# A change to a kernel

A Trainium2 kernel in raw Bass. Each change is traced through the code before it is run; then its result is given, and at the end why.

## The inputs

From the reference program:

~~~python
kernel_name = 'mk_xattn_ffn_d1_seqx_r8_f024b9'
~~~

The reference program's inputs, by name, type and shape:

~~~text
x: float32 [8, 256, 256]
ctx_512: float32 [8, 64, 64]
L0_xattn_Wq: float32 [256, 256]
L0_xattn_Wkv_expand: float32 [512, 64]
L0_xattn_Wout: float32 [256, 256]
L0_ffn_w1: float32 [1024, 256]
L0_ffn_g1: float32 [256]
L0_ffn_w2: float32 [1024, 256]
L0_ffn_g2: float32 [256]
L0_ffn_w3: float32 [256, 1024]
L0_ffn_g3: float32 [1024]
~~~

## The kernel

This version passes the check below. Parts that the changes do not touch are left out, as marked.

~~~python
import concourse.bass as bass
from concourse import mybir
from contextlib import ExitStack
fp32 = mybir.dt.float32
bf16 = mybir.dt.bfloat16
i16 = mybir.dt.int16
ALU = mybir.AluOpType
ACT = mybir.ActivationFunctionType
AX = mybir.AxisListType
P = 128
ROUND = 1.5 * 2.0 ** 23
INT_BIAS = 0x4080
MASKED = -1.0e36
CLIP = 1e-4
def need(engine, semaphore, value):
    if isinstance(value, int) and value <= 0:
        return
    engine.wait_ge(semaphore, value)
def build_program(nc, x_d, xT_d, ctxT_d, wqT_d, wkvT_d, woutT_d, w1T_d, g1_d, w2T_d, g2_d, w3T_d, g3_d, out_d):
    B, S, D = x_d.shape
    L, _, _, SK = ctxT_d.shape
    H = g3_d.shape[0]
    NH = 16
    HD = D // NH
    TB = S // P
    DC = D // P
    HC = H // P
    HPC = NH // DC
    PR = HPC // 2
    BD = TB * D
    NT = B * TB
    WN = H * D // P
    BLK = WN // P
    stack = ExitStack()
    with stack:
        def sb(name, shape, dt=fp32):
            return stack.enter_context(nc.sbuf_tensor(name, shape, dt))
        def bank(name, columns=512):
            return stack.enter_context(nc.psum_tensor(name, [P, columns], fp32))
        def sem(name):
            return stack.enter_context(nc.semaphore(name))
        x_sb = sb("x_sb", [P, NT * D])
        xT = sb("xT", [P, B, DC, S])
        w_in = sb("w_in", [P, 3 * WN])
        g12 = sb("g12", [P, 2, D])
        g3b = sb("g3b", [P, H])
        ident = sb("ident", [P, P])
        ident_h = sb("ident_h", [P, P], bf16)
        ones = sb("ones", [P, P])
# ... lines 50 to 64 stand in the diff
        ln_rstd = sb("ln_rstd", [P, NT])
        neg_half = sb("neg_half", [P, NT])
        ln_eps = sb("ln_eps", [P, NT])
        qT = sb("qT", [P, DC, S])
        row_max = sb("row_max", [P, TB, NH])
        probs = sb("probs", [P, TB, NH * SK])
        half_sum = sb("half_sum", [P, TB, NH, SK // 2])
        row_sum = sb("row_sum", [P, TB, NH])
        recip = sb("recip", [P, TB, NH])
        recip_w = sb("recip_w", [P, TB, D])
        probsT = sb("probsT", [P, 2 * PR, S])
        recipT = sb("recipT", [P, DC, S])
        attnT = sb("attnT", [P, DC, S])
# ... lines 78 to 85 left out
        wT = sb("wT", [P, 3 * WN], bf16)
        wide = bank("wide", 2048)
        bank4, bank5, bank6, bank7 = bank("bank4"), bank("bank5"), bank("bank6"), bank("bank7")
        halves = (bank6, bank7)
        down_banks, hT_banks = (bank4, bank7), (bank5, bank6)
        x0_in, x12_in, x_in, wq_ld, ctx_ld, wkv_ld, wout_ld, g_ld = map(sem, (
            "x0_in", "x12_in", "x_in", "wq_ld", "ctx_ld", "wkv_ld", "wout_ld", "g_ld"))
        xT0_in, xT12_in, xT_in = sem("xT0_in"), sem("xT12_in"), sem("xT_in")
# ... lines 94 to 107 stand in the diff
        abs_done, wsum_done, ws_ready, small_ready, inv_step, inv_ready = map(sem, (
            "abs_done", "wsum_done", "ws_ready", "small_ready", "inv_step", "inv_ready"))
        ln_in, ln_out, ath_steps, ath_ready = map(sem, ("ln_in", "ln_out", "ath_steps", "ath_ready"))
        tanh_ready = sem("tanh_ready")
        tern_ready = [sem(f"tern{i}_ready") for i in (1, 2, 3)]
        FIRST = 5
        def from_(b, first):
            return not isinstance(b, int) or b >= first
        def tokens_of(T):
            return FIRST + (T - 1) // 3, (T - 1) % 3
        def live(b):
            return not isinstance(b, int) or b < B
        def u_of(b):
            return u_other if b >= FIRST and (b - FIRST) % 2 == 0 else u
        def u_before(b):
            return b - 1 if b < FIRST else None if b == FIRST else b - 2
        xc = sb("xc", [P, TB, D])
        u = sb("u", [P, TB, 2, D])
        u_max = sb("u_max", [P, 2 * NT])
        fb_bn = sb("fb_bn", [P, TB, 6])
        fb_mv = sb("fb_mv", [P, TB, 2])
# ... lines 129 to 138 left out
        dq_x = sb("dq_x", [P, B * TB * 2])
        root_x = sb("root_x", [P, B * TB * 2])
        round_c = sb("round_c", [P, 2])
        q_x = sb("q_x", [P, TB, 2, D])
        xqT = sb("xqT", [P, B * TB, 2 * DC, P], bf16)
# ... lines 144 to 162 left out
        u_other = xT[:].rearrange("p b c s -> p (b c s)")[:, 0:TB * 2 * D].rearrange("p (t w d) -> p t w d", t=TB, w=2)
        q_last = probs
        hT_last = half_sum[:].rearrange("p t n k -> p (t n k)").bitcast(bf16).rearrange("p (t n k) -> p t n k", t=2, k=P)
        y = sb("y", [P, 2, D])
        b_bn, b_stats, xc_ready, u_ready, b_ve, b_a, u_max_ready = map(sem, (
            "b_bn", "b_stats", "xc_ready", "u_ready", "b_ve", "b_a", "u_max_ready"))
        fbb_ready, mx_ready, rmx_ready, qsx_ready, dqx_ready, rootx_ready, boundx_ready = map(sem, (
            "fbb_ready", "mx_ready", "rmx_ready", "qsx_ready", "dqx_ready", "rootx_ready", "boundx_ready"))
        qx_ready, xT_done, xqT_ready = map(sem, ("qx_ready", "xT_done", "xqT_ready"))
        up1_done, up2_done, gate_ready, hh_ready, sq_ready, c_ready, cm_ready = map(sem, (
            "up1_done", "up2_done", "gate_ready", "hh_ready", "sq_ready", "c_ready", "cm_ready"))
        bound_ready, w_down_ready, ms_ready, r_ready, rmh_ready, qsh_ready, dqh_ready = map(sem, (
            "bound_ready", "w_down_ready", "ms_ready", "r_ready", "rmh_ready", "qsh_ready", "dqh_ready"))
        qh_ready, hT_done, hT_ready, down_done, y_ready = map(sem, (
            "qh_ready", "hT_done", "hT_ready", "down_done", "y_ready"))
        stored = (sem("stored_even"), sem("stored_odd"))
        last_c_ready = sem("last_c_ready")
        hT_in = (sem("hT_in_even"), sem("hT_in_odd"))
        cast_ready, ql_ready, lastT_done, lastT_ready = map(sem, (
            "cast_ready", "ql_ready", "lastT_done", "lastT_ready"))
        LAST = NT - 2
# ... lines 184 to 194 left out
        def tile_cols(b, t, n=D):
            return bass.ds(b * BD + t * D, n)
        with nc.Block() as block:
            @block.sync
            def _(sp):
                def load_x(b0, n):
                    return sp.dma_start(
                        x_sb[:, b0 * BD:(b0 + n) * BD].rearrange("p (n d) -> p n d", d=D),
# ... lines 203 to 212 left out
                load_x(3, B - 3).then_inc(x_in, 16)
# ... lines 214 to 216 left out
                load_xT(3, B - 3).then_inc(xT_in, 16)
# ... lines 218 to 220 left out
                def store(T, t):
                    need(sp, y_ready, T + 1)
                    sp.dma_start(out_d.rearrange("b s d -> (b s) d")[bass.ds(T * P, P), :],
# ... lines 224 to 233 left out
                for t in range(TB):
                    sp.wait_ge(stored[t], 16 * B)
            @block.gpsimd
            def _(pool):
# ... lines 238 to 241 left out
                g.memset(key_half[:], 1.0).then_inc(ones_set, 1)
# ... lines 243 to 249 left out
                g.memset(round_c[:, 1:2], -float(INT_BIAS))
                g.memset(ones[:], 1.0).then_inc(const_set, 1)
# ... lines 252 to 254 left out
                g.affine_select(out=mask_h[:], in_=mask_h[:], compare_op=ALU.is_ge, fill=MASKED, base=0,
                                pattern=[[0, 2 * DC], [-1, SK]], channel_multiplier=1).then_inc(const_set, 1)
                g.affine_select(out=head_of[:], in_=head_of[:], compare_op=ALU.is_ge, fill=0.0, base=0,
                                pattern=[[-HD, HPC]], channel_multiplier=1).then_inc(ones_set, 1)
                g.affine_select(out=key_half[:, 0:1], in_=key_half[:, 0:1], compare_op=ALU.is_ge, fill=0.0,
                                base=SK - 1, pattern=[[0, 1]], channel_multiplier=-1)
                g.affine_select(out=key_half[:, 1:2], in_=key_half[:, 1:2], compare_op=ALU.is_ge, fill=0.0,
                                base=-SK, pattern=[[0, 1]], channel_multiplier=1)
                pool.wait_ge(ones_set, 5)
                g.affine_select(out=head_of[:], in_=head_of[:], compare_op=ALU.is_ge, fill=0.0, base=HD - 1,
                                pattern=[[HD, HPC]], channel_multiplier=-1).then_inc(const_set, 1)
                def row_scales(wave, b, n):
                    cols = slice(b * TB, (b + n) * TB)
                    pool.wait_ge(stats_done, b + n)
                    g.tensor_tensor(out=ln_ve[:, cols], in0=ln_mv[:, cols, 1], in1=ln_eps[:, cols],
                                    op=ALU.add).then_inc(ve_done, 1)
# ... lines 271 to 298 stand in the diff
                    instruction.then_inc(ath_steps, 1)
                    pool.wait_ge(ath_steps, ath_step[0])
                sq, poly, log, diff = (w_tmp[:, n, :] for n in range(4))
                def log_inputs():
                    pool.wait_ge(ws_ready, 1)
                    step(g.tensor_scalar(w_ln[:, 0, :], w_s[:], 1.0, None, ALU.add))
                    g.tensor_scalar(w_ln[:, 1, :], w_s[:], -1.0, 1.0, ALU.mult, ALU.add).then_inc(ln_in, 1)
                    step(g.tensor_tensor(out=sq, in0=w_s[:], in1=w_s[:], op=ALU.mult))
                def series(terms):
                    for n in terms:
                        if n == 11:
                            step(g.tensor_scalar(poly, sq, 2.0 / 13, 2.0 / 11, ALU.mult, ALU.add))
                            continue
                        step(g.tensor_tensor(out=poly, in0=poly, in1=sq, op=ALU.mult))
                        step(g.tensor_scalar(poly, poly, 2.0 / n, None, ALU.add))
                        if n == 1:
                            step(g.tensor_tensor(out=poly, in0=poly, in1=w_s[:], op=ALU.mult))
# ... lines 316 to 318 left out
                def log_branch():
                    pool.wait_ge(ln_out, 1)
                    pool.wait_ge(small_ready, 1)
                    step(g.tensor_tensor(out=log, in0=w_ln[:, 0, :], in1=w_ln[:, 1, :], op=ALU.subtract))
                    step(g.tensor_tensor(out=diff, in0=poly, in1=log, op=ALU.subtract))
                    step(g.tensor_tensor(out=diff, in0=diff, in1=w_small[:], op=ALU.mult))
                    step(g.tensor_tensor(out=diff, in0=log, in1=diff, op=ALU.add))
                    g.tensor_scalar(w_ath[:], diff, 0.5 / 127, None, ALU.mult).then_inc(ath_ready, 1)
                    pool.wait_ge(ath_ready, 1)
                    g.tensor_scalar(w_down[:], w_ath[:, 2:3], CLIP / 127, None, ALU.mult).then_inc(w_down_ready, 1)
                    g.tensor_scalar(w_least[:], w_ath[:, 2:3], CLIP, None, ALU.mult).then_inc(w_down_ready, 1)
                def half_sums(b):
                    for t in range(TB):
                        need(pool, sums_ready, TB * (b - 1) + t + 1)
                        need(pool, probs_ready, 2 * b + t + 1)
                        e = probs[:, t, :].rearrange("p (n h k) -> p n h k", h=2, k=SK // 2)
                        g.tensor_tensor(out=half_sum[:, t, :, :], in0=e[:, :, 0, :], in1=e[:, :, 1, :],
                                        op=ALU.add).then_inc(half_ready, 1)
                def factor(b):
                    need(pool, b_stats, b + 1)
                    g.tensor_tensor(out=fb_ve[:], in0=fb_mv[:, :, 1], in1=one_eps[:], op=ALU.mult).then_inc(b_ve, 1)
# ... lines 340 to 342 left out
                    g.tensor_tensor(out=fb_a[:, bass.ds(b * TB, TB)], in0=fb_ve[:], in1=neg_half[:, 0:TB],
                                    op=ALU.pow).then_inc(b_a, 1)
                    need(pool, b_a, b + 1)
                    g.tensor_tensor(out=fb_bound[:], in0=fb_a[:, bass.ds(b * TB, TB)], in1=over_clip[:],
                                    op=ALU.mult).then_inc(fbb_ready, 1)
                def token_scale(b):
# ... lines 349 to 351 left out
                    for t in range(TB):
                        last = g.tensor_scalar(qs_x[:, t, :], rm_x[:, t, :], 127.0, fb_bound[:, t:t + 1], ALU.mult, ALU.min)
                    last.then_inc(qsx_ready, 1)
                def scaled_tile(b, t):
                    need(pool, xc_ready, b + 1)
                    if u_before(b) is not None:
                        need(pool, qx_ready, 2 * u_before(b) + t + 1)
                    g.tensor_tensor(out=u_of(b)[:, t, :, :], in0=xc[:, t, :].unsqueeze(1).to_broadcast([P, 2, D]),
                                    in1=g12[:], op=ALU.mult).then_inc(u_ready, 1)
# ... lines 361 to 375 stand in the diff
                        scaled(j - 2)
                    if j == 2:
                        series((11, 9, 7, 5))
                    if j == 3:
                        series((3, 1))
                    if j == 4:
                        log_branch()
                    if live(j + 1):
                        half_sums(j + 1)
                def gained(T, t):
                    need(pool, hh_ready, T + 1)
                    need(pool, qh_ready, min(T - 1, LAST))
                    g.tensor_tensor(out=c_h[:, t, :], in0=hh[:, t, :], in1=g3b[:], op=ALU.mult).then_inc(c_ready, 1)
                def scales(T, t, b):
# ... lines 390 to 397 left out
                    g.tensor_tensor(out=bound_h[:, t, :], in0=r_h[:, now].to_broadcast([P, 2]), in1=bound_x[:, T, :],
                                    op=ALU.mult).then_inc(bound_ready, 1)
                def slot(T, t, b):
# ... lines 401 to 405 left out
                    if T > 0 and a < B:
                        if step_ < 2:
                            scaled_tile(a, step_)
                        else:
                            if a > FIRST:
                                factor(a)
                            token_scale(a)
                half_sums(0)
# ... lines 414 to 428 stand in the diff
            def _(pe):
                def transpose(out, in_, n=P):
                    return nc.tensor.matmul(out, in_, ident[0:n, 0:n], is_transpose=True, start=True, stop=True)
                pe.wait_ge(ident_set, 1)
                def values_of(b, bank_):
                    for n in range(2):
                        last = nc.tensor.matmul(bank_[:, n * D:(n + 1) * D], ctxT[:, b + n, :, :],
                                                wkvT[:, D:2 * D], start=True, stop=True)
                    last.then_inc(v_done, 1)
                def query(b):
                    need(pe, rT_ready, b - 2)
                    for oc in range(DC):
                        for kc in range(DC):
                            last = nc.tensor.matmul(bank5[:, oc * S:(oc + 1) * S], wqT[:, kc, oc * P:(oc + 1) * P],
                                                    xT[:].rearrange("p b c s -> p (b c s)")[:, bass.ds((b * DC + kc) * S, S)], start=(kc == 0), stop=(kc == DC - 1))
                    last.then_inc(q_done, 1)
                def mask(b):
                    need(pe, shifted, 2 * b)
                    for r in range(PR):
                        nc.tensor.matmul(wide[:, r * 512:r * 512 + 2 * P], ident_h[:], mask_h[:],
# ... lines 449 to 461 stand in the diff
                    need(pe, probs_ready, 2 * b + t + 1)
                    for g in range(2):
                        need(pe, pT_ready, 4 * b + 2 * t + g - 1)
                        for i in range(PR):
                            n = g * PR + i
                            last = transpose(halves[g][:, i * P:(i + 1) * P], probs[:, t, n * P:(n + 1) * P])
# ... lines 468 to 479 stand in the diff
                    need(pe, recip_wide, b + 1)
                    if live(b + 2):
                        need(pe, qT_ready, b + 3)
                    for c in range(DC):
                        for t in range(TB):
                            last = transpose(bank5[:, c * S + t * P:c * S + (t + 1) * P], recip_w[:, t, c * P:(c + 1) * P])
                    last.then_inc(rT_done, 1)
                def project(b):
                    need(pe, attnT_ready, b + 1)
                    for t in range(TB):
                        for c in range(DC):
                            last = nc.tensor.matmul(bank4[:, t * D:(t + 1) * D], attnT[:, c, t * P:(t + 1) * P],
                                                    woutT[:, c, :], start=(c == 0), stop=(c == DC - 1))
                    last.then_inc(wo_done, 1)
                def keep_warm(n):
                    for _ in range(n):
                        nc.tensor.matmul(wide[:, 1536:1536 + P], ones[:], ones[:], start=True, stop=True)
                pe.wait_ge(const_set, 1)
                keep_warm(8)
                pe.wait_ge(wq_ld, 16)
                for kc in range(DC):
                    last = nc.tensor.matmul(bank7[:, 0:D], ones[:], wqT[:, kc, :], start=(kc == 0), stop=(kc == DC - 1))
                last.then_inc(wq_summed, 1)
# ... lines 503 to 519 stand in the diff
                values_of(2, bank7)
                pe.wait_ge(v_set, 1)
                values_of(4, bank4)
                mask(1)
                def transposed(bank_, q, n):
                    return nc.tensor.matmul(bank_[:].bitcast(bf16)[:, n * P:(n + 1) * P], low_half(q), ident_h[:],
                                            is_transpose=True, start=True, stop=True)
                def tokens_T(b, bank_):
                    need(pe, xqT_ready, b)
                    for t in range(TB):
                        need(pe, qx_ready, 2 * b + t + 1)
                        for w in range(2):
                            for c in range(DC):
                                last = transposed(bank_, q_x[:, t, w, c * P:(c + 1) * P], (t * 2 + w) * DC + c)
                    last.then_inc(xT_done, 1)
                def weight_sum():
                    need(pe, bank4_free, 1)
                    pe.wait_ge(abs_done, 3)
                    nc.tensor.matmul(bank4[:, 0:3], ones[:], abs_sum[:], start=True, stop=True).then_inc(wsum_done, 1)
                def iteration(j):
                    if live(j + 1):
                        scores(j + 1)
                    if j == 0:
                        pe.wait_ge(v_set, 2)
# ... lines 544 to 546 left out
                    if from_(j, 1):
                        project(j - 1)
                    if from_(j, 3):
# ... lines 550 to 552 left out
                    if j == 0:
                        pe.wait_ge(v_set, 4)
                    if from_(j, 3):
                        need(pe, xqT_ready, j - 2)
                    if live(j + 2):
                        query(j + 2)
                    if live(j + 2):
# ... lines 560 to 570 left out
                for j in range(2, B - 1):
# ... lines 572 to 574 left out
                def xqT_cols(T, n):
                    return xqT[:].rearrange("p t n k -> p (t n k)")[:, bass.ds((T * 2 * DC + n) * P, P)]
                def up(T, t, b, w):
# ... lines 578 to 582 left out
                    w_cols = wT[:, w * WN:(w + 1) * WN].rearrange("p (c h) -> p c h", c=DC)
                    for n in range(H // 512):
                        for c in range(DC):
                            last = nc.tensor.matmul(wide[:, (w * 2 + n) * 512:(w * 2 + n + 1) * 512],
                                                    xqT_cols(T, w * DC + c), w_cols[:, c, n * 512:(n + 1) * 512],
                                                    start=(c == 0), stop=(c == DC - 1))
                    last.then_inc((up1_done, up2_done)[w], 1)
                def last_hidden_T(T, t):
                    need(pe, ql_ready, T + 1 - LAST)
                    for n in range(HC):
                        last = transposed(hT_banks[t], q_last[:, t, n * P:(n + 1) * P], n)
                    last.then_inc(lastT_done, 1)
                def down(T, t):
# ... lines 596 to 599 left out
                    if T == 0:
                        need(pe, bank4_free, B)
                    need(pe, y_ready, T - 1)
                    for n in range(HC):
                        last = nc.tensor.matmul(down_banks[t][:, 0:D], (hT if T < LAST else hT_last)[:, t, n, :],
                                                wT[:, 2 * WN + n * D:2 * WN + (n + 1) * D],
                                                start=(n == 0), stop=(n == HC - 1))
                    last.then_inc(down_done, 1)
                def slot(T, t, b):
# ... lines 609 to 620 left out
                    if step_ == 1 and a - 1 < B:
                        tokens_T(a - 1, hT_banks[a % 2])
                probs_T(7, 0)
                need(pe, shifted, 2 * B)
# ... lines 625 to 636 left out
            def _(act):
                a = nc.scalar
                def query_copy(b):
                    need(act, q_done, b + 1)
                    need(act, scores_done, b)
                    a.copy(qT[:].rearrange("p c s -> p (c s)"), bank5[:]).then_inc(qT_ready, 1)
                def probs_T_copy(b, t):
                    for g in range(2):
                        need(act, pT_done, 4 * b + 2 * t + g + 1)
                        a.copy(probsT[:, g * PR:(g + 1) * PR, t * P:(t + 1) * P],
                               halves[g][:].rearrange("p (n s) -> p n s", s=P)).then_inc(pT_ready, 1)
                def recip_widen(b):
                    need(act, recip_ready, b + 1)
                    a.copy(recip_w[:].rearrange("p t (n d) -> p (t n) d", d=HD),
                           recip[:].rearrange("p t n -> p (t n)").unsqueeze(2).to_broadcast(
                               [P, TB * NH, HD])).then_inc(recip_wide, 1)
                def recip_T_copy(b):
                    need(act, rT_done, b + 1)
                    a.copy(recipT[:].rearrange("p c s -> p (c s)"), bank5[:]).then_inc(rT_ready, 1)
                def exponentials(b, t):
                    need(act, shifted, 2 * b + t + 1)
                    a.activation(probs[:, t, :], probs[:, t, :], ACT.Exp,
                                 scale=ln_rstd[:, bass.ds(2 * b + t, 1)]).then_inc(probs_ready, 1)
                def abs_sums(i):
                    a.activation(wT[:, bass.ds(i * WN, WN)], w_in[:, bass.ds(i * WN, WN)], ACT.Abs,
                                 accum_out=abs_sum[:, bass.ds(i, 1)]).then_inc(abs_done, 1)
                def weight_sums(i):
                    act.wait_ge(w_ld[i], 16)
                    abs_sums(i)
                def weight_tanh(i):
                    a.activation(tern[i], w_in[:, bass.ds(i * WN, WN)], ACT.Tanh,
                                 scale=w_inv[:, bass.ds(i, 1)]).then_inc(tanh_ready, 1)
# ... lines 669 to 679 stand in the diff
                act.wait_ge(rstd_done, 1)
                exponentials(0, 0)
                values_copy(2, bank7)
                exponentials(0, 1)
                values_copy(4, bank4)
                def quantise(b):
                    need(act, u_ready, 2 * b + 2)
                    need(act, qsx_ready, b + 1)
                    need(act, xT_done, b)
                    for t in range(TB):
                        for w in range(2):
                            last = a.activation(q_x[:, t, w, :], u_of(b)[:, t, w, :], ACT.Identity,
                                                scale=qs_x[:, t, w:w + 1], bias=round_c[:, 0:1])
                        last.then_inc(qx_ready, 1)
                def tokens_T_copy(b, bank_):
                    need(act, xT_done, b + 1)
                    n = TB * 2 * DC * P
                    a.activation(xqT[:].rearrange("p t n k -> p (t n k)")[:, bass.ds(b * n, n)], bank_[:].bitcast(i16),
                                 ACT.Identity, bias=round_c[:, 1:2]).then_inc(xqT_ready, 1)
                def iteration(j):
                    if from_(j, 2):
                        recip_T_copy(j - 1)
                    if j < 5:
                        weight_tanh(j - 2)
                    if from_(j, 3):
# ... lines 705 to 707 left out
                    if from_(j, 3):
# ... lines 709 to 711 left out
                    query_copy(j + 2)
# ... lines 713 to 721 left out
                query_copy(2)
                recip_T_copy(0)
                weight_sums(1)
                recip_widen(1)
                probs_T_copy(1, 0)
                weight_sums(2)
                exponentials(2, 0)
                exponentials(2, 1)
                query_copy(3)
                probs_T_copy(1, 1)
# ... lines 732 to 745 stand in the diff
                def silu(T, t, b):
                    need(act, up1_done, T + 1)
                    need(act, dqx_ready, b + 1)
                    a.activation(gate[:, t, :], wide[:, 0:H], ACT.Silu,
                                 scale=dq_x[:, bass.ds(2 * T, 1)]).then_inc(gate_ready, 1)
                def square(T, t, b):
                    need(act, hh_ready, T + 1)
                    need(act, rootx_ready, b + 1)
                    a.activation(sq_junk[:, t, :], hh[:, t, :], ACT.Square, scale=root_x[:, bass.ds(2 * T + 1, 1)],
                                 accum_out=sum_sq[:, t:t + 1]).then_inc(sq_ready, 1)
                def quantise_hidden(T, t):
                    need(act, qsh_ready, T + 1)
                    need(act, hT_in[t], 16 * (T // 2))
                    a.activation(q_h[:, t, :], c_h[:, t, :], ACT.Copy, scale=qs_h[:, t:t + 1]).then_inc(qh_ready, 1)
# ... lines 760 to 763 left out
                def slot(T, t, b):
# ... lines 765 to 773 left out
                    if step_ == 0 and a - 1 < B:
                        quantise(a - 1)
                    if step_ == 1 and a - 1 < B:
# ... lines 777 to 795 left out
            def _(dve):
                v = nc.vector
                def measure(b):
                    for t in range(TB):
                        v.bn_stats(ln_bn[:, TB * b + t, :], x_sb[:, tile_cols(b, t)]).then_inc(bn_done, 1)
                    need(dve, bn_done, 2 * b + 2)
                def aggregate(b):
                    for t in range(TB):
                        last = v.bn_aggr(ln_mv[:, TB * b + t, :], ln_bn[:, TB * b + t, :])
                    last.then_inc(stats_done, 1)
                def by_head(ap, t):
                    return ap[:].rearrange("p (r t n k) -> p r t n k", r=PR, t=TB, k=SK)[:, :, t, :, :]
                def by_pair(ap):
                    return ap.rearrange("p (r n) -> p r n", r=PR)
                def maximum(b, t):
                    need(dve, scores_done, b + 1)
                    v.tensor_reduce(out=by_pair(row_max[:, t, :]), in_=by_head(wide, t), op=ALU.max,
                                    axis=AX.X).then_inc(max_ready, 1)
                def shift(b, t):
                    need(dve, max_ready, 2 * b + t + 1)
                    need(dve, pT_done, 4 * b - 2 + 2 * t if not isinstance(b, int) or b else 0)
                    v.tensor_tensor(probs[:, t, :].rearrange("p (r n k) -> p r n k", r=PR, k=SK), by_head(wide, t),
                                    by_pair(row_max[:, t, :]).unsqueeze(3).to_broadcast([P, PR, 2 * DC, SK]),
                                    ALU.subtract).then_inc(shifted, 1)
                def sums(b):
                    for t in range(TB):
                        need(dve, half_ready, TB * b + t + 1)
# ... lines 823 to 825 left out
                    need(dve, recip_wide, b)
                    v.reciprocal(recip[:], row_sum[:]).then_inc(recip_ready, 1)
                def divide(b):
                    need(dve, pv_done, b + 1)
                    need(dve, rT_ready, b + 1)
                    v.tensor_tensor(attnT[:].rearrange("p c s -> p (c s)"), bank4[:],
                                    recipT[:].rearrange("p c s -> p (c s)"), ALU.mult).then_inc(attnT_ready, 1)
                def residual(b):
                    need(dve, wo_done, b + 1)
                    cols = bass.ds(b * BD, BD)
                    v.tensor_tensor(x_sb[:, cols], bank4[:], x_sb[:, cols], ALU.add).then_inc(bank4_free, 1)
                dve.wait_ge(ident_set, 1)
                v.tensor_copy(ident_h[:], ident[:]).then_inc(cast_set, 1)
# ... lines 839 to 860 stand in the diff
                    need(dve, b_bn, 2 * b + 2)
                def aggregate_sum(b):
                    for t in range(TB):
                        last = v.bn_aggr(fb_mv[:, t, :], fb_bn[:, t, :])
                    last.then_inc(b_stats, 1)
                def centre(b):
                    need(dve, b_stats, b + 1)
                    for t in range(TB):
                        last = v.tensor_scalar(xc[:, t, :], x_sb[:, tile_cols(b, t)], fb_mv[:, t, 0:1], None,
                                               ALU.subtract)
                    last.then_inc(xc_ready, 1)
                def token_max(b):
                    need(dve, u_ready, 2 * b + 2)
                    v.tensor_reduce(out=u_max[:, bass.ds(b * 2 * TB, 2 * TB)].rearrange("p (t w) -> p t w", w=2), in_=u_of(b)[:, :, :, :],
                                    op=ALU.max, axis=AX.X, apply_absolute_value=True).then_inc(u_max_ready, 1)
                def token_recip(b):
                    need(dve, u_max_ready, b + 1)
                    need(dve, qsx_ready, b)
                    v.reciprocal(rm_x[:].rearrange("p t w -> p (t w)"),
                                 u_max[:, bass.ds(b * 2 * TB, 2 * TB)]).then_inc(rmx_ready, 1)
                def dequant(b, n):
# ... lines 882 to 884 left out
                    v.tensor_tensor(m_x[:, tiles, :], u_max[:, cols].rearrange("p (t w) -> p t w", w=2),
                                    fb_a[:, tiles].unsqueeze(2).to_broadcast([P, n * TB, 2]), ALU.mult).then_inc(mx_ready, n)
                    dve.wait_ge(mx_ready, b + n)
                    v.scalar_tensor_tensor(out=dq_x[:, cols].rearrange("p (t w) -> p t w", w=2), in0=m_x[:, tiles, :],
                                           scalar=CLIP, in1=w_ath[:, 0:2].unsqueeze(1).to_broadcast([P, n * TB, 2]),
                                           op0=ALU.max, op1=ALU.mult).then_inc(dqx_ready, n)
                    dve.wait_ge(dqx_ready, b + n)
                    v.tensor_scalar(root_x[:, cols], dq_x[:, cols], float(H) ** -0.5, None,
                                    ALU.mult).then_inc(rootx_ready, n)
                    v.tensor_scalar(bound_x[:, tiles, 0], dq_x[:, cols].rearrange("p (t w) -> p t w", w=2)[:, :, 1],
                                    127 / CLIP, None, ALU.mult).then_inc(boundx_ready, n)
                    dve.wait_ge(boundx_ready, 2 * b + n)
                    v.tensor_scalar(bound_x[:, tiles, 1], bound_x[:, tiles, 0], w_down[:], None,
                                    ALU.mult).then_inc(boundx_ready, n)
                def iteration(j):
                    front = from_(j, 2)
                    sums(j)
                    if from_(j, 1):
# ... lines 903 to 907 left out
                    if from_(j, 1):
# ... lines 909 to 911 left out
                        weight_scales()
                    if from_(j, 1):
                        measure_sum(j - 1)
                    if front:
                        token_max(j - 2)
                    if j == B - 2:
                        divide(j)
                    elif from_(j, 1):
# ... lines 920 to 926 stand in the diff
                    dve.wait_ge(wsum_done, 1)
                    v.tensor_scalar(w_s[:], bank4[:, 0:3], 1.0 / (H * D), None, ALU.mult).then_inc(ws_ready, 1)
                    dve.wait_ge(ws_ready, 1)
                    v.tensor_scalar(w_small[:], w_s[:], 0.25, None, ALU.is_lt).then_inc(small_ready, 1)
                    v.tensor_scalar(w_inv[:], w_s[:], 1e-8, None, ALU.add).then_inc(inv_step, 1)
                    dve.wait_ge(inv_step, 1)
                    v.reciprocal(w_inv[:], w_inv[:]).then_inc(inv_ready, 1)
                dve.wait_ge(x_in, 16)
                for b in (3, 4):
                    measure(b)
                    aggregate(b)
# ... lines 938 to 942 left out
                for b in range(5, B):
                    measure(b)
                    aggregate(b)
                for j in range(1, B - 2):
# ... lines 947 to 950 left out
                def gated(T, t):
                    need(dve, gate_ready, T + 1)
                    need(dve, up2_done, T + 1)
                    v.tensor_tensor(hh[:, t, :], gate[:, t, :], wide[:, H:2 * H], ALU.mult).then_inc(hh_ready, 1)
                def gained(T, t):
                    need(dve, hh_ready, T + 1)
                    need(dve, qh_ready, T - 1)
                    v.tensor_tensor(c_h[:, t, :], hh[:, t, :], g3b[:], ALU.mult).then_inc(last_c_ready, 1)
# ... lines 959 to 963 left out
                def quantise_last(T, t):
                    need(dve, qsh_ready, T + 1)
                    v.tensor_scalar(q_last[:, t, :], c_h[:, t, :], qs_h[:, t:t + 1], ROUND + INT_BIAS, ALU.mult,
# ... lines 967 to 977 left out
                def hidden_scale(T, t):
# ... lines 979 to 982 left out
                    v.tensor_scalar(qs_h[:, one], rm_h[:, one], 127.0, bound_h[:, t, 0:1], ALU.mult, ALU.min).then_inc(qsh_ready, 1)
                def hidden_worth(T, t):
                    one = slice(t, t + 1)
                    need(dve, y_ready, T - 3)
                    v.tensor_scalar(dq_h[:, T % 4:T % 4 + 1], c_max[:, one], bound_h[:, t, 1:2], w_least[:], ALU.mult,
                                    ALU.max).then_inc(dqh_ready, 1)
                def finish(T, t, b):
# ... lines 990 to 992 left out
                    v.scalar_tensor_tensor(out=y[:, t, :], in0=down_banks[t][:, 0:D], scalar=dq_h[:, T % 4:T % 4 + 1],
                                           in1=x_sb[:, bass.ds(T * D, D)], op0=ALU.mult,
                                           op1=ALU.add).then_inc(y_ready, 1)
                def slot(T, t, b):
# ... lines 997 to 1012 left out
                    if step_ == 2 and a < B:
                        token_max(a)
                        token_recip(a)
                    if step_ == 0 and FIRST + 1 < a < B:
# ... lines 1017 to 1025 left out
                    if step_ == 0 and FIRST + 1 < a < B:
                        need(dve, fbb_ready, a)
                        aggregate_sum(a)
                    if step_ == 0 and FIRST < a < B:
                        centre(a)
                    if step_ == 1 and a - 1 in (5, 7):
                        dequant(a - 2, 2)
                    if T == 1:
                        residual(7)
                sums(7)
                residual(6)
                gated(0, 0)
# ... lines 1038 to 1043 stand in the diff
def _layouts(x, ctx, wq, wkv, wout, w1, g1, w2, g2, w3, g3):
    import numpy as np
    def chunks(w):
        return w.T.reshape(w.shape[1] // P, P, w.shape[0]).transpose(1, 0, 2)
    def by_pair(w):
        return w.reshape(*w.shape[:-1], 4, 2, 32).swapaxes(-2, -3).reshape(w.shape)
    D = x.shape[2]
    wkvT = wkv.T
    return {
        "x": x,
        "xT": x.reshape(x.shape[0], x.shape[1], D // P, P).transpose(3, 0, 2, 1),
        "ctxT": np.repeat(ctx.transpose(2, 0, 1)[:, :, None, :], 2, axis=2),
        "wqT": by_pair(chunks(wq)),
        "wkvT": np.concatenate([by_pair(wkvT[:, :D]), wkvT[:, D:]], axis=1),
# ... lines 1058 to 1078 left out
~~~

## The check

Each version is built for the chip and then run in the instruction-level simulator with its race detector on. The run must end, and the outputs must be finite and agree with the reference within bounds. A version can fail by a data race, a semaphore race, a deadlock, NaN or inf, wrong values, a read of memory that it has not written, or a refusal by the build. The simulator fills memory that was never written with NaN and refuses most reads of bytes that still belong to an earlier tile.

## Change 1, to the kernel above

~~~diff
--- before.py
+++ after.py
@@ -50,15 +50,14 @@
         mask_h = sb("mask_h", [P, 2 * DC, SK], bf16)
         head_of = sb("head_of", [P, HPC])
         half_of = sb("half_of", [P, 2])
+        key_scale = sb("key_scale", [P, 2])
         key_half = sb("key_half", [P, 2])
         wqT = sb("wqT", [P, DC, D])
         woutT = sb("woutT", [P, DC, D])
         wkvT = sb("wkvT", [L, 2 * D])
         ctxT = sb("ctxT", [L, B, 2, SK])
-        kT = sb("kT", [P, DC, B * SK])
-        v_all = sb("v_all", [P, B, D])
-        k_pair = sb("k_pair", [P, DC, 2, SK])
-        v_pair = sb("v_pair", [P, 2 * PR, 2, HD])
+        k_pair = sb("k_pair", [P, DC, B, 2, SK])
+        v_pair = sb("v_pair", [P, B, 2 * PR, 2, HD])
         ln_bn = sb("ln_bn", [P, NT, 6])
         ln_mv = sb("ln_mv", [P, NT, 2])
         ln_ve = sb("ln_ve", [P, NT])
@@ -94,14 +93,17 @@
         w_ld = [sem(f"w{i}_ld") for i in (1, 2, 3)]
         ones_set, const_set, ident_set, cast_set = map(sem, (
             "ones_set", "const_set", "ident_set", "cast_set"))
-        wq_summed, wq_centred, kT_done, kT_set, v_done, v_set = map(sem, (
-            "wq_summed", "wq_centred", "kT_done", "kT_set", "v_done", "v_set"))
+        wq_summed, wq_centred, kT_done, v_done, v_set = map(sem, (
+            "wq_summed", "wq_centred", "kT_done", "v_done", "v_set"))
+        k_set = (sem("k0_set"), sem("k1_set"))
+        key_banks = (bank6, bank4)
         bn_done, stats_done, ve_done, rstd_done = map(sem, (
             "bn_done", "stats_done", "ve_done", "rstd_done"))
-        q_done, qT_ready, kp_ready, vp_ready = map(sem, ("q_done", "qT_ready", "kp_ready", "vp_ready"))
+        q_done, qT_ready = map(sem, ("q_done", "qT_ready"))
         scores_done, max_ready, shifted, probs_ready, sums_ready, recip_ready = map(sem, (
             "scores_done", "max_ready", "shifted", "probs_ready", "sums_ready", "recip_ready"))
-        recip_wide, half_of_set, half_ready = sem("recip_wide"), sem("half_of_set"), sem("half_ready")
+        recip_wide, half_of_set, key_scale_set, half_ready = map(sem, (
+            "recip_wide", "half_of_set", "key_scale_set", "half_ready"))
         pT_done, pT_ready, pv_done, rT_done, rT_ready, attnT_ready = map(sem, (
             "pT_done", "pT_ready", "pv_done", "rT_done", "rT_ready", "attnT_ready"))
         wo_done, bank4_free = sem("wo_done"), sem("bank4_free")
@@ -271,28 +273,9 @@
                     pool.wait_ge(ve_done, wave)
                     g.tensor_tensor(out=ln_rstd[:, cols], in0=ln_ve[:, cols], in1=neg_half[:, cols],
                                     op=ALU.pow).then_inc(rstd_done, 1)
-                def keys(b):
-                    need(pool, scores_done, b)
-                    g.tensor_tensor(
-                        out=k_pair[:], in0=kT[:, :, bass.ds(b * SK, SK)].unsqueeze(2).to_broadcast([P, DC, 2, SK]),
-                        in1=half_of[:].unsqueeze(1).unsqueeze(3).to_broadcast([P, DC, 2, SK]),
-                        op=ALU.mult).then_inc(kp_ready, 1)
-                def values(b):
-                    need(pool, pv_done, b)
-                    v = v_all[:].rearrange("p b d -> p (b d)")[:, bass.ds(b * D, D)]
-                    g.tensor_tensor(
-                        out=v_pair[:], in0=v.rearrange("p (n h d) -> p n h d", h=2, d=HD),
-                        in1=key_half[:].unsqueeze(1).unsqueeze(3).to_broadcast([P, 2 * PR, 2, HD]),
-                        op=ALU.mult).then_inc(vp_ready, 1)
                 pool.wait_ge(const_set, 3)
                 row_scales(1, 0, 1)
-                pool.wait_ge(kT_set, 2)
-                pool.wait_ge(half_of_set, 1)
-                keys(0)
                 row_scales(2, 1, 2)
-                keys(1)
-                pool.wait_ge(v_set, 1)
-                values(0)
                 ath_step = [0]
                 def step(instruction):
                     ath_step[0] += 1
@@ -361,15 +344,18 @@
                 def scaled(b):
                     for t in range(TB):
                         scaled_tile(b, t)
+                def pool_centre(b):
+                    need(pool, b_stats, b + 1)
+                    for t in range(TB):
+                        last = g.tensor_scalar(xc[:, t, :], x_sb[:, tile_cols(b, t)], fb_mv[:, t, 0:1], None,
+                                               ALU.subtract)
+                    last.then_inc(xc_ready, 1)
                 def iteration(j):
                     if from_(j, 3):
                         token_scale(j - 3)
-                    if from_(j, 1):
-                        values(j)
                     if from_(j, 2):
                         factor(j - 2)
-                    if live(j + 2):
-                        keys(j + 2)
+                        pool_centre(j - 2)
                     if 0 <= j - 4 < 3:
                         ternary(j - 4)
                     if from_(j, 2):
@@ -414,15 +400,14 @@
                 row_scales(3, 3, 2)
                 iteration(0)
                 row_scales(4, 5, B - 5)
-                pool.wait_ge(v_set, 4)
                 pool.wait_ge(g_ld, 48)
                 iteration(1)
                 log_inputs()
                 for j in range(2, B - 1):
                     iteration(j)
                 token_scale(4)
-                values(7)
                 factor(5)
+                pool_centre(5)
                 slot(0, 0, 0)
                 schedule(slot)
             @block.tensor
@@ -449,13 +434,12 @@
                                          start=True, stop=True)
                 def scores(b):
                     need(pe, qT_ready, b + 1)
-                    need(pe, kp_ready, b + 1)
                     for t in range(TB):
                         for c in range(DC):
                             for r in range(PR):
                                 rows, at = slice(32 * r, 32 * r + 32), r * 512 + (t * DC + c) * P
                                 last = nc.tensor.matmul(wide[:, at:at + P], qT[rows, c, t * P:(t + 1) * P],
-                                                        k_pair[rows, c, :, :], start=(t == 1), stop=True,
+                                                        k_pair[rows, c, b, :, :], start=(t == 1), stop=True,
                                                         skip_group_check=True)
                     last.then_inc(scores_done, 1)
                 def probs_T(b, t):
@@ -468,12 +452,12 @@
                         last.then_inc(pT_done, 1)
                 def weigh(b):
                     need(pe, pT_ready, 4 * b + 4)
-                    need(pe, vp_ready, b + 1)
+                    need(pe, v_set, min(b // 2 + 1, 4))
                     need(pe, bank4_free, b)
                     for c in range(DC):
                         for r in range(PR):
                             last = nc.tensor.matmul(bank4[32 * r:32 * r + 32, c * S:(c + 1) * S],
-                                                    v_pair[:, c * PR + r, :, :], probsT[:, c * PR + r, :],
+                                                    v_pair[:, b, c * PR + r, :, :], probsT[:, c * PR + r, :],
                                                     start=True, stop=True)
                     last.then_inc(pv_done, 1)
                 def recip_T(b):
@@ -503,17 +487,20 @@
                 pe.wait_ge(ctx_ld, 16)
                 pe.wait_ge(wkv_ld, 16)
                 for c in range(DC):
-                    last = nc.tensor.matmul(wide[:, (2 + c) * 512:(3 + c) * 512], wkvT[:, c * P:(c + 1) * P],
+                    last = nc.tensor.matmul(key_banks[c][:], wkvT[:, c * P:(c + 1) * P],
                                             ctxT[:, :, 0, :], start=True, stop=True)
                 last.then_inc(kT_done, 1)
                 pe.wait_ge(xT0_in, 16)
                 pe.wait_ge(wq_centred, 1)
                 query(0)
-                pe.wait_ge(kT_set, 2)
+                for c in range(DC):
+                    pe.wait_ge(k_set[c], 1)
                 pe.wait_ge(cast_set, 1)
                 pe.wait_ge(const_set, 3)
                 mask(0)
                 scores(0)
+                for c in range(DC):
+                    pe.wait_ge(k_set[c], 2)
                 pe.wait_ge(xT12_in, 16)
                 query(1)
                 values_of(0, bank4)
@@ -669,11 +656,24 @@
                 act.dma_start(wqT[:], wqT_d).then_inc(wq_ld, 16)
                 act.dma_start(wkvT[:], wkvT_d).then_inc(wkv_ld, 16)
                 act.wait_ge(kT_done, 1)
-                a.activation(kT[:, 1, :], wide[:, 1536:2048], ACT.Copy, scale=float(HD) ** -0.5).then_inc(kT_set, 1)
+                act.wait_ge(key_scale_set, 1)
+                def keys_copy(b, n):
+                    for h in range(2):
+                        last = a.activation(k_pair[:, 1, b:b + n, h, :],
+                                            key_banks[1][:, b * SK:(b + n) * SK].rearrange("p (b k) -> p b k", k=SK),
+                                            ACT.Copy, scale=key_scale[:, h:h + 1])
+                    last.then_inc(k_set[1], 1)
                 def values_copy(b, bank_):
                     act.wait_ge(v_done, b // 2 + 1)
-                    a.copy(v_all[:, b:b + 2, :].rearrange("p b d -> p (b d)"), bank_[:]).then_inc(v_set, 1)
+                    for h in range(2):
+                        last = a.activation(v_pair[:, b:b + 2, :, h, :].rearrange("p b n d -> p (b n) d"),
+                                            bank_[:].rearrange("p (n h d) -> p n h d", h=2, d=HD)[:, :, h, :],
+                                            ACT.Copy, scale=key_half[:, h:h + 1])
+                    last.then_inc(v_set, 1)
+                keys_copy(0, 2)
                 query_copy(0)
+                keys_copy(2, B - 2)
+                act.wait_ge(const_set, 3)
                 query_copy(1)
                 values_copy(0, bank4)
                 act.wait_ge(const_set, 3)
@@ -732,14 +732,14 @@
                 recip_T_copy(1)
                 act.wait_ge(ln_in, 1)
                 a.activation(w_ln[:], w_ln[:], ACT.Ln).then_inc(ln_out, 1)
+                act.wait_ge(inv_ready, 1)
+                weight_tanh(0)
                 recip_widen(2)
                 probs_T_copy(2, 0)
-                act.wait_ge(inv_ready, 1)
-                weight_tanh(0)
                 act.wait_ge(rstd_done, 4)
                 exponentials(3, 0)
+                query_copy(4)
                 exponentials(3, 1)
-                query_copy(4)
                 probs_T_copy(2, 1)
                 for j in range(3, B - 2):
                     iteration(j)
@@ -839,22 +839,33 @@
                 dve.wait_ge(const_set, 3)
                 v.tensor_reduce(out=half_of[:], in_=head_of[:].rearrange("p (r h) -> p h r", h=2), op=ALU.add,
                                 axis=AX.X).then_inc(half_of_set, 1)
+                dve.wait_ge(half_of_set, 1)
+                v.tensor_scalar(key_scale[:], half_of[:], float(HD) ** -0.5, None, ALU.mult).then_inc(key_scale_set, 1)
                 dve.wait_ge(wq_summed, 1)
                 v.scalar_tensor_tensor(out=wqT[:], in0=bank7[:, 0:D].unsqueeze(1).to_broadcast([P, DC, D]),
                                        scalar=-1.0 / D, in1=wqT[:], op0=ALU.mult, op1=ALU.add).then_inc(wq_centred, 1)
                 dve.wait_ge(kT_done, 1)
-                v.tensor_scalar(kT[:, 0, :], wide[:, 1024:1536], float(HD) ** -0.5, None, ALU.mult).then_inc(kT_set, 1)
+                dve.wait_ge(key_scale_set, 1)
+                def keys(b, n):
+                    for h in range(2):
+                        last = v.tensor_scalar(k_pair[:, 0, b:b + n, h, :],
+                                               key_banks[0][:, b * SK:(b + n) * SK].rearrange("p (b k) -> p b k", k=SK),
+                                               key_scale[:, h:h + 1], None, ALU.mult)
+                    last.then_inc(k_set[0], 1)
+                keys(0, 2)
                 dve.wait_ge(x0_in, 16)
                 measure(0)
                 aggregate(0)
+                keys(2, B - 2)
                 dve.wait_ge(x12_in, 16)
-                for b in (1, 2):
-                    measure(b)
-                    aggregate(b)
+                measure(1)
                 maximum(0, 0)
                 maximum(0, 1)
                 shift(0, 0)
                 shift(0, 1)
+                aggregate(1)
+                measure(2)
+                aggregate(2)
                 def measure_sum(b):
                     for t in range(TB):
                         v.bn_stats(fb_bn[:, t, :], x_sb[:, tile_cols(b, t)]).then_inc(b_bn, 1)
@@ -920,7 +931,6 @@
                         need(dve, b_bn, 2)
                     if from_(j, 1):
                         aggregate_sum(j - 1)
-                        centre(j - 1)
                     if front:
                         token_recip(j - 2)
                 def weight_scales():
@@ -1038,6 +1048,7 @@
                 need(dve, bank4_free, FIRST + 2)
                 measure_sum(FIRST + 1)
                 need(dve, fbb_ready, FIRST + 1)
+                need(dve, xc_ready, FIRST + 1)
                 aggregate_sum(FIRST + 1)
                 divide(7)
                 schedule(slot)
~~~

### Trace

**Step 1. Hunks in order.**
- Buffers: `kT` and `v_all` go. `k_pair` becomes [P, DC, B, 2, SK], `v_pair` becomes [P, B, 2*PR, 2, HD], and `key_scale` [P, 2] is new.
- Semaphores: `kT_set`, `kp_ready`, `vp_ready` go; `k_set` (two) and `key_scale_set` arrive; `key_banks = (bank6, bank4)`.
- Pool: `keys`, `values` and their waits go; `pool_centre` is added in `iteration` and once for b=5.
- PE: `scores` and `weigh` index b and wait differently; keys go to bank6/bank4; `k_set` waits 1 then 2.
- ACT: `keys_copy`, a masked `values_copy`, a `const_set` wait; `weight_tanh(0)` and `query_copy(4)` move earlier.
- DVE: `key_scale`, `keys(0,2)`, `keys(2,B-2)`; aggregates move; `centre(j-1)` goes; a `xc_ready` wait is added.

**Step 2. Shapes and space.** `bank_` rearranged has 512 columns for two batches, so D=256, DC=2, HD=16, PR=4. Score tiles are P=128 columns with 2*SK, so SK=64; keys fill 512 columns, so B=8. Removed bytes per partition: 4096+8192+1024+1024=14336. Added: 8192+8192+8=16392. Growth is 2056 bytes; the total cannot be formed because declarations are left out.

`key_banks[c][:]` is [P,512], one full bank. `v_pair[:, b:b+2, :, h, :]` has strides 256 for b and 32 for n; 8*32=256, so `(b n)` merges to 16 rows of 16. The input `(n h d)` at one h is also [P,16,16]. `k_pair[..., b:b+n, h, :]` is [P,n,64], as is its source. The shapes agree.

**Step 3. Key values.** `half_of[p,h]` is 1 where p//16 has parity h. `key_scale` is that times 1/4. The old path scaled by 1/4 and then multiplied by `half_of`, so the products are equal. `key_scale` waits `half_of_set`, and both readers wait `key_scale_set` 1. VectorE and ScalarE may read PSUM, and all outputs are in SBUF. ACT.Copy with a [P,1] scale is the form `quantise_hidden` uses.

**Step 4. Banks 6 and 4.** PE writes both, then increments `kT_done`. DVE reads bank6 and ACT reads bank4, while PE goes to bank5 in `query(0)` and to `wide` in `mask(0)` and `scores(0)`. Could PE overwrite unread keys for b=2..7? `values_of(0, bank4)` follows `pe.wait_ge(k_set[c], 2)` for both c, and every `probs_T` into bank6 is later in the same program. The Trainium skill's PSUM page makes even two readers in one bank and quadrant a collision; here each bank has a single reader. Bank7, read for `wq_centred`, is rewritten only after the PE waits on it.

**Step 5. Start-up, deadlock question.** DVE: `keys(0,2)` gives `k_set[0]`=1. ACT: `keys_copy(0,2)` gives `k_set[1]`=1, then `query_copy(0)` gives `qT_ready`=1. PE runs `scores(0)`, then waits for 2. ACT's second copy follows without PE help; DVE's needs only `x0_in` and `bn_done` 2. DVE then does `measure(1)` (`bn_done` 4) and `maximum(0,0)` on `scores_done` 1. `aggregate(1)` after `shift(0,1)` only delays Pool's `row_scales(2,1,2)`, whose `stats_done` 3 is produced with no Pool dependency. No cycle appears.

**Step 6. `key_half` moved to ACT.** The two selects on `key_half` carry no increment. The later `head_of` select does: `.then_inc(const_set, 1)`, the third counted. It is a later Pool instruction; each Q7 core takes its share in order, and completion requires all eight cores, so its increment covers the selects. ACT has `wait_ge(const_set, 3)` before `values_copy(0, bank4)`.

**Step 7. Values on PE.** `weigh(b)` waits `v_set` 1,1,2,2,...,4 for b=0..7, matching copies of 0,2,4,6. Does `weigh(0)` clobber bank4 holding values of 4? `iteration(0)` has `pe.wait_ge(v_set, 4)`. The position of `weigh` is left out, but that wait is unchanged. `v_pair` now has a slot for each b, so the old `pv_done` guard has nothing to protect; likewise `scores_done` for `k_pair`.

**Step 8. `pool_centre` and `fb_mv`.** Pool now reads `fb_mv[:, t, 0:1]` after `factor(b)` has incremented `fbb_ready`. May DVE's `aggregate_sum(b+1)` overwrite it too early? In DVE `iteration(j)`, before `aggregate_sum(j-1)`, `token_max(j-2)` does `need(dve, u_ready, 2*(j-2)+2)`. At j=2 that is `u_ready` 2, produced by `scaled(0)` behind `pool_centre(0)`. At j=4 it is 6, behind `pool_centre(2)`. At j=6 it is 10, behind `pool_centre(4)`. j=1 has no earlier reader. Next, `aggregate_sum(6)` must follow `pool_centre(5)`; `u_ready` 12 comes later in the slots, and the new `need(dve, xc_ready, FIRST + 1)`, value 6, closes that. For batch 7 the centre of 6 is DVE's own; Pool's `scaled_tile(6)` waits `xc_ready` 7 before `factor(6)`, so `fbb_ready` 7 covers both that centre and `factor(6)`.

**Step 9. `xc`, `x_sb` and `xc_ready`.** Pool's `xc` writes for b wait `b_stats` b+1, which DVE raises after `token_max(b-1)` has waited `u_ready` 2b, so Pool's own reads for b-1 are over. Its consumer waits `xc_ready` b+1. `x_sb` of b was finished by `residual(b)`, read by `measure_sum`, then `b_stats` b+1. Pool supplies increments 1..6 and DVE 7 and 8. Can DVE's increment stand in for Pool's? DVE has already waited for 6, so no. `centre(6)` writes `xc` after `token_max(5)` needs `u_ready` 12, so Pool's reads for 5 are over. `pool_centre(5)` needs `b_stats` 6, from DVE's sixth iteration, which does not wait for the sixth centre; no cycle. A [P,1] scalar in a Pool tensor_scalar already occurs in `token_scale`.

**Step 10. ACT moves.** `weight_tanh(0)` waits `inv_ready`. ACT has just waited `ln_in`, which implies `ws_ready`; from there DVE reaches `inv_ready` with no outside wait. The definition of `tern` is left out, so an alias cannot be judged.

`query_copy(4)` needs `q_done` 5 and `scores_done` 4. `exponentials(3,1)` needs `shifted` 8, hence `pT_done` 12, the end of `probs_T(2,1)`. Could `query(4)` wait on that exponential? Its printed wait is `rT_ready` 2, met by `recip_T_copy(1)` earlier on ACT; `project(1)` before it needs batch 1 only. `scores(3)` opens that PE iteration, so `qT` is free.

**Step 11. Waits lost with Pool's blocks.** `u_other` overlays `xT` of early batches, once behind `scores_done` through `keys`. It is written in slots after `b_stats` 6, which follows `residual(5)`, `wo_done` and PE's early queries. Still ordered. No printed line uses a removed name.

**Step 12. Weighing.** No fault was found in the printed lines. The riskiest new access is Pool's read of `fb_mv`, closed by `token_max`'s `u_ready` wait inside iterations and by `need(dve, xc_ready, FIRST + 1)` at the tail. What remains open is hidden aliases of `tern` and the space total. The forecast is that the version passes.

Verdict before the run: it passes the check (chance of passing: 84 in 100).

### Result

The version passed the check.

## Why change 1 passed

A near version failed with a semaphore race:

~~~text
SemaphoreRace: PE (I-640) waits for semaphore $121 k_set >= 2, which can be met by DVE (I-2079) (incremented it to 1), Activation (I-1672) (incremented it to 2) and also by Activation (I-1672) (incremented it to 2), Activation (I-1676) (incremented it to 4): on hardware the wait may pass after either.
~~~

From that version to this one (the hunks that bear on the fault; one other is left out):

~~~diff
--- before.py
+++ after.py
@@ -94,6 +94,8 @@
         ones_set, const_set, ident_set, cast_set = map(sem, (
             "ones_set", "const_set", "ident_set", "cast_set"))
-        wq_summed, wq_centred, kT_done, k_set, v_done, v_set = map(sem, (
-            "wq_summed", "wq_centred", "kT_done", "k_set", "v_done", "v_set"))
+        wq_summed, wq_centred, kT_done, v_done, v_set = map(sem, (
+            "wq_summed", "wq_centred", "kT_done", "v_done", "v_set"))
+        k_set = (sem("k0_set"), sem("k1_set"))
+        key_banks = (bank6, bank4)
         bn_done, stats_done, ve_done, rstd_done = map(sem, (
             "bn_done", "stats_done", "ve_done", "rstd_done"))
@@ -492,10 +494,12 @@
                 pe.wait_ge(wq_centred, 1)
                 query(0)
-                pe.wait_ge(k_set, 2)
+                for c in range(DC):
+                    pe.wait_ge(k_set[c], 1)
                 pe.wait_ge(cast_set, 1)
                 pe.wait_ge(const_set, 3)
                 mask(0)
                 scores(0)
-                pe.wait_ge(k_set, 4)
+                for c in range(DC):
+                    pe.wait_ge(k_set[c], 2)
                 pe.wait_ge(xT12_in, 16)
                 query(1)
@@ -657,7 +661,7 @@
                     for h in range(2):
                         last = a.activation(k_pair[:, 1, b:b + n, h, :],
-                                            wide[:, 1536 + b * SK:1536 + (b + n) * SK].rearrange("p (b k) -> p b k", k=SK),
+                                            key_banks[1][:, b * SK:(b + n) * SK].rearrange("p (b k) -> p b k", k=SK),
                                             ACT.Copy, scale=key_scale[:, h:h + 1])
-                    last.then_inc(k_set, 1)
+                    last.then_inc(k_set[1], 1)
                 def values_copy(b, bank_):
                     act.wait_ge(v_done, b // 2 + 1)
@@ -846,7 +850,7 @@
                     for h in range(2):
                         last = v.tensor_scalar(k_pair[:, 0, b:b + n, h, :],
-                                               wide[:, 1024 + b * SK:1024 + (b + n) * SK].rearrange("p (b k) -> p b k", k=SK),
+                                               key_banks[0][:, b * SK:(b + n) * SK].rearrange("p (b k) -> p b k", k=SK),
                                                key_scale[:, h:h + 1], None, ALU.mult)
-                    last.then_inc(k_set, 1)
+                    last.then_inc(k_set[0], 1)
                 keys(0, 2)
                 dve.wait_ge(x0_in, 16)
@@ -1045,4 +1049,5 @@
                 measure_sum(FIRST + 1)
                 need(dve, fbb_ready, FIRST + 1)
+                need(dve, xc_ready, FIRST + 1)
                 aggregate_sum(FIRST + 1)
                 divide(7)
~~~

The easiest place to break is the handover of `k_pair` to PE, because DVE writes chunk 0 and ACT writes chunk 1, in two instalments each. `pe.wait_ge(k_set[c], 1)` before `scores(0)`, and later `pe.wait_ge(k_set[c], 2)`, keep it right. In `k_set = (sem("k0_set"), sem("k1_set"))` the first is raised only by DVE's `keys` and the second only by ACT's `keys_copy`. A count of 1 therefore means that engine's batches 0 and 1 are written.

The near version had one `k_set`, raised by both engines, and `pe.wait_ge(k_set, 2)`. The message names two ways to meet it: DVE (I-2079) with Activation (I-1672), or Activation (I-1672) with Activation (I-1676). The second leaves chunk 0 possibly unwritten when `scores(0)` reads it. The fault in the message is that Activation (I-1676), which the wait did not count on, is ordered neither after the wait nor after DVE (I-2079), which it did count on.

`xc_ready` also has two raisers, Pool for batches 0 to 5 and DVE for 6 and 7. There `need(dve, xc_ready, FIRST + 1)` makes DVE wait for Pool's six before adding its own. Whether the near version, which lacks that line, would fail there as well is not shown: its message reports only `k_set`.

On a chip. No chip run of this version is shown, and a pass in the simulator leaves that open.

The trace in hindsight. The forecast was right. Step 5 kept the two key counters apart (`k_set[0]` by DVE, `k_set[1]` by ACT), and step 9 asked whether one engine's increment can stand in for another's, though only for `xc_ready`. Step 12 ranked `fb_mv` riskiest and never named the `k_set` split as a protection. Step 5 is false in "produced with no Pool dependency": DVE has `dve.wait_ge(const_set, 3)`, raised by Pool. No cycle follows, since Pool passed `pool.wait_ge(const_set, 3)` before its row scales. Step 9's order of `centre(6)` after `token_max(5)` rests on a left-out schedule, step 7 on the unseen position of `weigh`. The pass settles for the checker the open doubts over the space total and the `tern` alias.

To carry over. When a change makes two engines each deliver part of a buffer in several instalments, check for every wait whether one engine's later increment could replace the other's first. Either give each engine its own semaphore, or order each increment that a wait does not count after that wait or after the increments that it counts.
